# A change to a kernel

A Trainium2 kernel in raw Bass. Each change is traced through the code before it is run; then its result is given, and at the end why.

## The inputs

From the reference program:

~~~python
kernel_name = 'mk_prb_d1_jaxref_r8_3b4b7d'
~~~

The reference program's inputs, by name, type and shape:

~~~text
L0_attn_x: float32 [16, 512, 128]
L0_attn_Wq: float32 [128, 128]
L0_attn_bq: float32 [128]
L0_attn_Wk: float32 [128, 128]
L0_attn_bk: float32 [128]
L0_attn_Wv: float32 [128, 128]
L0_attn_bv: float32 [128]
L0_attn_Wo: float32 [128, 128]
L0_attn_bo: float32 [128]
L0_ffn_gate_w: float32 [32, 128]
L0_ffn_gate_bias: float32 [32]
L0_ffn_expert_gate: float32 [32, 64, 128]
L0_ffn_expert_up: float32 [32, 64, 128]
L0_ffn_expert_down: float32 [32, 128, 64]
L0_ffn_shared_gate: float32 [128, 128]
L0_ffn_shared_up: float32 [128, 128]
L0_ffn_shared_down: float32 [128, 128]
~~~

## The kernel

This version passes the check below. Parts that the changes do not touch are left out, as marked.

~~~python
from contextlib import ExitStack
import numpy as np
import concourse.bass as bass
from concourse import mybir
F32 = mybir.dt.float32
F32R = mybir.dt.float32r
ALU = mybir.AluOpType
ACT = mybir.ActivationFunctionType
AX = mybir.AxisListType
P = 128
B, S, D = 16, 512, 128
TILES = S // P
HEADS, DH = 16, 8
PER, GROUPS = 4, 4
E, I = 32, 64
N_GROUP, TOP_K = 4, 8
PER_GROUP = E // N_GROUP
ROUTED_SCALING = 2.5
EPS = 1e-5
PAIRS = E // 2
UNITS = PAIRS + 1
NEVER = -3e38
PREP_INPUTS, PREP_LOGITS, PREP_WEIGHTS = 5, 8, 15
C_IDENT = 0
C_NEG_W = C_IDENT + P
C_NEG_Q = C_NEG_W + 1
C_NEG_K = C_NEG_Q + 1
C_NEG_AUX = C_NEG_K + 1
C_RANK = C_NEG_AUX + 1
C_POW = C_RANK + TILES * N_GROUP
C_MASK_Q = C_POW + TILES
C_MASK_K = C_MASK_Q + P
C_AUX = C_MASK_K + P
C_END = C_AUX + S
def expert_phase(nc, t, dram):
    with ExitStack() as ctx:
        def sb(name, shape, dt=F32):
            return ctx.enter_context(nc.sbuf_tensor(name, shape, dt))
        def psum(name, shape):
            return ctx.enter_context(nc.psum_tensor(name, shape, F32))
        def sem(name):
            return ctx.enter_context(nc.semaphore(name))
        x_rows, xt_hi, xt_lo, const = t["x_rows"], t["xt_hi"], t["xt_lo"], t["const"]
        ident = const[:, C_IDENT:C_IDENT + P]
        WIDE = PAIRS * P
# ... lines 46 to 48 left out
        wd = sb("wd", [P, UNITS, D])
# ... lines 50 to 63 left out
        TG = TILES * N_GROUP
# ... lines 65 to 80 left out
        wt_round = sb("wt_round", [2 * E, S], F32R)
        wt = sb("wt", [2 * E, S], F32R)
        silu = [sb(f"silu{n}", [P, S]) for n in range(2)]
        hidden = sb("hidden", [P, S])
        weighted = [sb(f"weighted{n}", [P, S]) for n in range(2)]
        ffn_t = sb("ffn_t", [D, S])
        gate_ps = [psum(f"gate_ps{n}", [P, S]) for n in range(2)]
        up_ps = [psum(f"up_ps{n}", [P, S]) for n in range(2)]
        spread_ps = [psum(f"spread_ps{n}", [P, S]) for n in range(2)]
        ffn_ps = psum("ffn_ps", [P, S])
        prep_ps = psum("prep_ps", [P, S])
        x_in = [sem("x_in0"), sem("x_in1")]
# ... lines 93 to 96 left out
        zeroed = sem("zeroed")
# ... lines 98 to 104 left out
        step = sem("step")
        prep_full, prep_free = sem("prep_full"), sem("prep_free")
        gate_full, gate_free = sem("gate_full"), sem("gate_free")
        up_full, up_free = sem("up_full"), sem("up_free")
        spread_full, spread_free = sem("spread_full"), sem("spread_free")
        ffn_free = sem("ffn_free")
        weighted_full, weighted_free = sem("weighted_full"), sem("weighted_free")
        PREP_USES = 4
        W_EARLY = 4
        block = ctx.enter_context(nc.Block())
        @block.sync
        def _(sp):
            sp.dma_start(const[:, :], dram["const"]).then_inc(const_in, 16)
            for b in range(2):
                at = slice(b * TILES, (b + 1) * TILES)
                sp.dma_start(x_rows[:, at, :], dram["x"][:, at, :]).then_inc(x_in[b], 16)
            sp.dma_start(gate_w[:, :], dram["gate_w"]).then_inc(small_in, 16)
            sp.dma_start(gate_b[:, :, :], dram["gate_b"]).then_inc(small_in, 16)
            sp.dma_start(bo[:, :], dram["bo"]).then_inc(small_in, 16)
            sp.dma_start(wg_raw[:, :], dram["wg"]).then_inc(wg_in, 16)
            sp.dma_start(wu_raw[:, :], dram["wu"]).then_inc(wu_in, 16)
            sp.dma_start(wd[:, :, :], dram["wd"]).then_inc(wd_in, 16)
            sp.wait_ge(w_split, 1)
            sp.dma_start(pick_raw, dram["pick"]).then_inc(pick_in, 16)
            with sp.Fori(1, B // 2) as it:
                for half in range(2):
                    sp.wait_ge(x_in[half], it * 16)
                    at = bass.ds((it * 2 + half) * TILES, TILES)
                    sp.dma_start(x_rows[:, at, :], dram["x"][:, at, :]).then_inc(x_in[half], 16)
            sp.wait_ge(x_in[0], B // 2 * 16)
            sp.dma_start(x_rows[:, B * TILES:, :], dram["x"][:, 0:TILES, :]).then_inc(x_in[0], 16)
        @block.gpsimd
        def _(pool):
            for d in range(3):
                pool.memset(beats[d][:, :, :], 0.0).then_inc(zeroed, 1)
            pool.wait_ge(const_in, 16)
            def inverse_deviation(count):
                pool.wait_ge(has_var, count)
                pool.tensor_tensor(rstd[:, :], var_eps[:, :], const[:, C_POW:C_POW + TILES], ALU.pow).then_inc(has_rstd, 1)
            inverse_deviation(1)
            with pool.Fori(0, B) as b:
                inverse_deviation(b + 2)
        @block.scalar
        def _(act):
            act.sem_inc(gate_free, 2)
            act.sem_inc(ffn_free, 1)
            def copy_inputs(n, splits):
                if splits is not None:
                    act.wait_ge(has_xt, splits)
                act.wait_ge(prep_full, n)
                act.copy(xt_raw[:, :], prep_ps[:, :]).then_inc(prep_free, 1)
            def gate_tanh(n):
                act.wait_ge(prep_full, n)
                act.activation(th[:, :, :].rearrange("p t e -> p (t e)"), prep_ps[:, 0:TILES * E], ACT.Tanh, scale=0.5).then_inc(prep_free, 1)
            def round_weights(n):
                act.wait_ge(prep_full, n)
                act.copy(wt_round[:, :], prep_ps[0:2 * E, :]).then_inc(has_wt_round, 1)
            copy_inputs(1, None)
            gate_tanh(2)
            act.wait_ge(wg_in, 16)
            act.copy(wg_hi[:, :], wg_raw[:, :]).then_inc(w_rounded, 1)
            act.wait_ge(wu_in, 16)
            act.copy(wu_hi[:, :], wu_raw[:, :]).then_inc(w_rounded, 1)
            act.wait_ge(small_in, 48)
            act.wait_ge(pick_in, 16)
            act.copy(pick[:, :, :].rearrange("p a b -> p (a b)"), pick_raw).then_inc(picked, 1)
            round_weights(3)
            def finish_ffn(b):
                act.wait_ge(weighted_free, (b + 1) * UNITS + 2)
                act.wait_ge(prep_free, b * PREP_USES + W_EARLY + 1)
                act.activation(ffn_t[:, :], ffn_ps[:, :], ACT.Identity, bias=bo[:, 0:1]).then_inc(ffn_free, 1)
            with act.Fori(0, B // 2) as it:
                for half in range(2):
                    b = it * 2 + half
                    uses = b * PREP_USES + W_EARLY
                    for u in range(UNITS):
                        k = half * UNITS + u
                        done = it * (2 * UNITS) + k
                        act.wait_ge(gate_full, done + 1)
                        act.wait_ge(up_free, done + 1)
                        act.activation(silu[k % 2][:, :], gate_ps[k % 2][:, :], ACT.Silu).then_inc(gate_free, 1)
                        if k == UNITS:
                            finish_ffn(it * 2)
                        if u == PREP_INPUTS:
                            copy_inputs(uses + 1, b + 1)
                        if u == PREP_LOGITS:
                            gate_tanh(uses + 2)
                        if u == PREP_WEIGHTS:
                            round_weights(uses + 3)
                finish_ffn(it * 2 + 1)
        @block.vector
        def _(dve):
            V = nc.vector
            dve.sem_inc(prep_free, 1)
            dve.sem_inc(up_free, 2)
            dve.sem_inc(spread_free, 2)
            count = [0, 0]
            def then(instruction):
                instruction.then_inc(step, 1)
                count[1] += 1
                dve.wait_ge(step, count[0] + count[1])
            def variance(b):
                rows = x_rows[:, bass.ds(b * TILES, TILES), :]
                for i in range(TILES):
                    last = V.bn_stats(stats[:, i, :], rows[:, i, :])
                then(last)
                V.memset(spare[:, :], 0.0)
                for i in range(TILES):
                    last = V.bn_aggr(mean_var[:, i, :], stats[:, i, :])
                then(last)
                V.tensor_scalar(var_eps[:, :], mean_var[:, :, 1], EPS, None, ALU.add).then_inc(has_var, 1)
            def normalise(b, n):
                rows = x_rows[:, bass.ds(b * TILES, TILES), :]
                dve.wait_ge(has_rstd, n)
                for i in range(TILES):
                    last = V.tensor_scalar(xn[:, i, :], rows[:, i, :], mean_var[:, i, 0:1], rstd[:, i:i + 1], ALU.subtract, ALU.mult)
                last.then_inc(has_xn, 1)
            def split_inputs(b, n):
                dve.wait_ge(prep_free, n)
                at = bass.ds(b * S, S)
                then(V.tensor_copy(xt_hi[:, at], xt_raw[:, :]))
                V.tensor_tensor(xt_lo[:, at], xt_raw[:, :], xt_hi[:, at].bitcast(F32), ALU.subtract).then_inc(has_xt, 1)
            def grp(a):
                return a[:, :, :].rearrange("p t (g e) -> p (t g) e", g=N_GROUP)
            def group_scores(n):
                dve.wait_ge(prep_free, n)
                then(V.tensor_scalar(scores[:, :, :], th[:, :, :], 0.5, 0.5, ALU.mult, ALU.add))
                then(V.tensor_tensor(choice[:, :, :], scores[:, :, :], gate_b[:, :, :], ALU.add))
                c = grp(choice)
                V.tensor_tensor(hi1[:, :, :], c[:, :, 0:4], c[:, :, 4:8], ALU.max)
                then(V.tensor_tensor(lo1[:, :, :], c[:, :, 0:4], c[:, :, 4:8], ALU.min))
                V.tensor_tensor(hi2[:, :, :], hi1[:, :, 0:2], hi1[:, :, 2:4], ALU.max)
                V.tensor_tensor(lo2a[:, :, :], hi1[:, :, 0:2], hi1[:, :, 2:4], ALU.min)
                then(V.tensor_tensor(lo2b[:, :, :], lo1[:, :, 0:2], lo1[:, :, 2:4], ALU.max))
                then(V.tensor_tensor(lo2[:, :, :], lo2a[:, :, :], lo2b[:, :, :], ALU.max))
                V.tensor_tensor(hi3[:, :], hi2[:, :, 0], hi2[:, :, 1], ALU.max)
                V.tensor_tensor(lo3a[:, :], hi2[:, :, 0], hi2[:, :, 1], ALU.min)
                then(V.tensor_tensor(lo3b[:, :], lo2[:, :, 0], lo2[:, :, 1], ALU.max))
                then(V.tensor_tensor(lo3[:, :], lo3a[:, :], lo3b[:, :], ALU.max))
                then(V.tensor_tensor(group_score[:, :, :].rearrange("p t g -> p (t g)"), hi3[:, :], lo3[:, :], ALU.add))
            def choose_groups():
                g = group_score
                for d in (1, 2, 3):
                    last = V.tensor_tensor(beats[d - 1][:, :, d:N_GROUP], g[:, :, 0:N_GROUP - d], g[:, :, d:N_GROUP], ALU.is_ge)
                then(last)
                for d in (1, 2, 3):
                    last = V.tensor_tensor(net[d - 1][:, :, :], beats[d - 1][:, :, d:N_GROUP + d], beats[d - 1][:, :, 0:N_GROUP], ALU.subtract)
                then(last)
                then(V.tensor_tensor(net[0][:, :, :], net[0][:, :, :], net[1][:, :, :], ALU.add))
                then(V.tensor_tensor(net[0][:, :, :], net[0][:, :, :], net[2][:, :, :], ALU.add))
                rank = const[:, C_RANK:C_RANK + TG].rearrange("p (t g) -> p t g", t=TILES)
                then(V.tensor_tensor(group_on[:, :, :], net[0][:, :, :], rank, ALU.is_ge))
                on = group_on[:, :, :].rearrange("p t g -> p (t g)").unsqueeze(2).to_broadcast([P, TG, PER_GROUP])
                then(V.tensor_tensor(grp(masked), grp(choice), on, ALU.mult))
                then(V.tensor_scalar(masked[:, :, :], masked[:, :, :], 0.0, None, ALU.add))
# ... lines 260 to 269 left out
            def weigh_experts():
                then(V.tensor_reduce(w_sum[:, :], chosen[:, :, :], AX.X, ALU.add))
                then(V.tensor_scalar(w_sum[:, :], w_sum[:, :], 1e-20, None, ALU.add))
                then(V.reciprocal(w_sum[:, :], w_sum[:, :]))
                then(V.tensor_scalar(w_sum[:, :], w_sum[:, :], ROUTED_SCALING, None, ALU.mult))
                over = w_sum[:, :].unsqueeze(2).to_broadcast([P, TILES, E])
                for n in range(2):
                    last = V.tensor_tensor(w_row[:, :, n, :], chosen[:, :, :], over, ALU.mult)
                last.then_inc(has_w_row, 1)
            def split_weights(n):
                dve.wait_ge(has_wt_round, n)
                V.scalar_tensor_tensor(wt[:, :], wt_round[:, :].bitcast(F32), const[0:2 * E, C_NEG_W:C_NEG_W + 1],
                                       prep_ps[0:2 * E, :], ALU.mult, ALU.add).then_inc(prep_free, 1)
            def add_output(b):
                dve.wait_ge(prep_full, (b + 1) * PREP_USES + W_EARLY)
                rows = x_rows[:, bass.ds(b * TILES, TILES), :]
                V.tensor_tensor(rows, prep_ps[:, :].rearrange("p (t d) -> p t d", t=TILES), rows, ALU.add).then_inc(prep_free, 1)
            dve.wait_ge(const_in, 16)
            dve.wait_ge(zeroed, 3)
            dve.wait_ge(x_in[0], 16)
            variance(0)
            normalise(0, 1)
            split_inputs(0, 2)
            dve.wait_ge(small_in, 48)
            group_scores(3)
            choose_groups()
            choose_experts()
# ... lines 297 to 300 left out
            dve.wait_ge(w_rounded, 2)
            V.tensor_tensor(wu_lo[:, :], wu_raw[:, :], wu_hi[:, :].bitcast(F32), ALU.subtract).then_inc(w_split, 1)
            split_weights(1)
            dve.wait_ge(prep_full, 4)
            dve.sem_inc(prep_free, 1)
            with dve.Fori(0, B // 2) as it:
                for half in range(2):
                    b = it * 2 + half
                    uses = b * PREP_USES + W_EARLY
                    count[0] = (b + 1) * steps_each
                    count[1] = 0
                    for u in range(UNITS):
                        k = half * UNITS + u
                        done = it * (2 * UNITS) + k
                        dve.wait_ge(up_full, done + 1)
                        dve.wait_ge(gate_free, done + 3)
                        if u == 0:
                            dve.wait_ge(weighted_free, done + 1)
                            V.tensor_tensor(weighted[k % 2][:, :], up_ps[k % 2][:, :], silu[k % 2][:, :], ALU.mult).then_inc(up_free, 1)
                        else:
                            V.tensor_tensor(hidden[:, :], up_ps[k % 2][:, :], silu[k % 2][:, :], ALU.mult).then_inc(up_free, 1)
                            pair = b * PAIRS + u - 1
                            dve.wait_ge(up_free, done + 3)
                            dve.wait_ge(spread_full, pair + 1)
                            dve.wait_ge(weighted_free, done + 1)
                            V.tensor_tensor(weighted[k % 2][:, :], spread_ps[(u - 1) % 2][:, :], hidden[:, :], ALU.mult).then_inc(spread_free, 1)
                        if k == UNITS + 1:
                            add_output(it * 2)
                        if u == 2:
                            dve.wait_ge(x_in[1 - half], (it + 1 + half) * 16)
                            variance(b + 1)
                        if u == 3:
                            normalise(b + 1, b + 2)
                        if u == PREP_INPUTS + 1:
                            split_inputs(b + 1, uses + 2)
                        if u == PREP_LOGITS + 1:
                            group_scores(uses + 3)
                        if u == PREP_LOGITS + 2:
                            choose_groups()
                        if u == PREP_LOGITS + 3:
                            choose_experts()
                        if u == PREP_LOGITS + 4:
                            weigh_experts()
                    split_weights(b + 2)
                add_output(it * 2 + 1)
            assert count[1] == steps_each
        @block.tensor
        def _(pe):
            pe.sem_inc(weighted_free, 2)
            def transpose_inputs(n, use):
                pe.wait_ge(has_xn, n)
                pe.wait_ge(prep_free, use + 1)
                for i in range(TILES):
                    last = pe.transpose(prep_ps[:, i * P:(i + 1) * P], xn[:, i, :], ident)
                last.then_inc(prep_full, 1)
            def route(use):
                pe.wait_ge(prep_free, use + 1)
                for i in range(TILES):
                    last = pe.matmul(prep_ps[:, i * E:(i + 1) * E], xt_raw[:, i * P:(i + 1) * P], gate_w[:, :], start=True, stop=True)
                last.then_inc(prep_full, 1)
            def transpose_weights(n, use):
                pe.wait_ge(has_w_row, n)
                pe.wait_ge(prep_free, use + 1)
                for i in range(TILES):
                    last = pe.matmul(prep_ps[0:2 * E, i * P:(i + 1) * P], w_row[:, i, :, :].rearrange("p a e -> p (a e)"), ident, start=True, stop=True)
                last.then_inc(prep_full, 1)
            def transpose_output(b):
                pe.wait_ge(ffn_free, b + 2)
                pe.wait_ge(prep_free, (b + 1) * PREP_USES + W_EARLY)
                for i in range(TILES):
                    last = pe.transpose(prep_ps[:, i * P:(i + 1) * P], ffn_t[:, i * P:(i + 1) * P], ident)
                last.then_inc(prep_full, 1)
            def project(out, hi, lo, u, x_hi, x_lo):
                at = slice(u * P, (u + 1) * P)
                pe.matmul(out[:, :], hi[:, at], x_hi, start=True, stop=False)
                pe.matmul(out[:, :], hi[:, at], x_lo, start=False, stop=False)
                return pe.matmul(out[:, :], lo[:, at], x_hi, start=False, stop=True)
            def down(it, k):
                u = k % UNITS
                done = it * (2 * UNITS) + k
                if u == 0:
                    pe.wait_ge(up_free, done + 3)
                    pe.wait_ge(ffn_free, it * 2 + k // UNITS + 1)
                else:
                    pe.wait_ge(spread_free, (it * 2 + k // UNITS) * PAIRS + u + 2)
                pe.matmul(ffn_ps[:, :], wd[:, u, :], weighted[k % 2][:, :], start=u == 0, stop=u == UNITS - 1).then_inc(weighted_free, 1)
            pe.wait_ge(const_in, 16)
            transpose_inputs(1, 0)
            pe.wait_ge(small_in, 48)
            route(1)
            transpose_weights(1, 2)
            pe.wait_ge(prep_free, 4)
            pe.sem_inc(prep_full, 1)
            pe.wait_ge(w_split, 2)
            pe.wait_ge(picked, 1)
            pe.wait_ge(wd_in, 16)
            with pe.Fori(0, B // 2) as it:
                for half in range(2):
                    b = it * 2 + half
                    uses = b * PREP_USES + W_EARLY
                    x_hi, x_lo = xt_hi[:, bass.ds(b * S, S)], xt_lo[:, bass.ds(b * S, S)]
                    pe.wait_ge(has_xt, b + 1)
                    for u in range(UNITS):
                        k = half * UNITS + u
                        done = it * (2 * UNITS) + k
                        pe.wait_ge(gate_free, done + 1)
                        project(gate_ps[k % 2], wg_hi, wg_lo, u, x_hi, x_lo).then_inc(gate_full, 1)
                        if k:
                            down(it, k - 1)
                        if k == UNITS + 1:
                            transpose_output(it * 2)
                        pe.wait_ge(up_free, done + 1)
                        project(up_ps[k % 2], wu_hi, wu_lo, u, x_hi, x_lo).then_inc(up_full, 1)
                        if u:
                            pair = b * PAIRS + u - 1
                            if u == 1:
                                pe.wait_ge(prep_free, uses)
                            pe.wait_ge(spread_free, pair + 1)
                            pe.matmul(spread_ps[(u - 1) % 2][:, :], pick[:, u - 1, :], wt[:, :], start=True, stop=True).then_inc(spread_full, 1)
                        if u == PREP_INPUTS:
                            transpose_inputs(b + 2, uses)
                        if u == PREP_LOGITS:
                            route(uses + 1)
                        if u == PREP_WEIGHTS:
                            transpose_weights(b + 2, uses + 2)
                down(it, 2 * UNITS - 1)
                transpose_output(it * 2 + 1)
def attention_phase(nc, t, dram):
    with ExitStack() as ctx:
        def sb(name, shape, dt=F32):
            return ctx.enter_context(nc.sbuf_tensor(name, shape, dt))
        def psum(name, shape):
            return ctx.enter_context(nc.psum_tensor(name, shape, F32))
        def sem(name):
            return ctx.enter_context(nc.semaphore(name))
        x_rows, xt_hi, xt_lo, const = t["x_rows"], t["xt_hi"], t["xt_lo"], t["const"]
        ident = const[:, C_IDENT:C_IDENT + P]
        GW = GROUPS * P
        wq_raw, wk_raw = sb("wq_raw", [D, GW]), sb("wk_raw", [D, GW])
# ... lines 440 to 462 left out
        divisor = sb("divisor", [P, TILES, PER])
        heads_out = sb("heads_out", [P, TILES, D])
        heads_out_t = sb("heads_out_t", [D, S])
        result = sb("result", [P, TILES, D])
        max_ps = [psum(f"max_ps{n}", [P, 2, S]) for n in range(2)]
        score_ps = [psum(f"score_ps{n}", [P, S]) for n in range(2)]
        sums_ps = psum("sums_ps", [P, S])
        misc_ps = psum("misc_ps", [P, S])
        weights_in = sem("weights_in")
        zeroed = sem("zeroed")
        weights_scaled, aux_summed, aux_rounded = sem("weights_scaled"), sem("aux_summed"), sem("aux_rounded")
        weights_rounded, weights_split = sem("weights_rounded"), sem("weights_split")
# ... lines 475 to 484 left out
        projected, result_full, result_out = sem("projected"), sem("result_full"), sem("result_out")
        MISC_EARLY, MISC_GROUP, MISC_SEQ = 6, 3, 3 * GROUPS + 1
        QB = [3, 2, 1, 0]
        block = ctx.enter_context(nc.Block())
        @block.sync
        def _(sp):
            for dst, name in ((wq_raw, "wq"), (wk_raw, "wk"), (wv_raw, "wv"), (wo, "wo"), (bv, "bv")):
                sp.dma_start(dst[:, :], dram[name]).then_inc(weights_in, 16)
            sp.dma_start(aux_raw[:, :, :], dram["aux_bias"]).then_inc(weights_in, 16)
            sp.dma_start(aux_const[:, :, :], dram["aux_const"]).then_inc(weights_in, 16)
            def load_sequence(b):
                for dst, src in zip(x_seq, (xt_hi, xt_lo)):
                    sp.dma_start(dst[:, :].bitcast(F32), src[:, bass.ds(b * S, S)].bitcast(F32)).then_inc(seq_in, 16)
            load_sequence(0)
            with sp.Fori(0, B) as b:
                sp.wait_ge(misc_full, b * MISC_SEQ + MISC_EARLY + MISC_GROUP + 2)
                load_sequence(b + 1)
                sp.wait_ge(result_full, b + 2)
                sp.dma_start(dram["out"][:, bass.ds(b * TILES, TILES), :], result[:, :, :]).then_inc(result_out, 16)
            sp.wait_ge(result_out, (B + 1) * 16)
            sp.wait_ge(seq_in, (B + 1) * 32)
        @block.gpsimd
        def _(pool):
            pool.memset(max_cols[:, :, :].bitcast(F32), 0.0).then_inc(zeroed, 1)
            pool.memset(values[:, :, :, :], 0.0).then_inc(zeroed, 1)
            pool.wait_ge(zeroed, 2)
            pool.memset(values[:, :, :, DH:DH + 1], 1.0).then_inc(ones_set, 1)
        @block.scalar
        def _(act):
            act.sem_inc(score_free, 2)
            act.wait_ge(weights_in, 7 * 16)
            act.mul(wq_raw[:, :], wq_raw[:, :], DH ** -0.5).then_inc(weights_scaled, 1)
            act.copy(ident_r[:, :], ident)
            act.copy(masks[:, :, :].rearrange("p a b -> p (a b)"), const[:, C_MASK_Q:C_MASK_Q + 2 * P])
            act.copy(aux_rows[:, :], const[0:3, C_AUX:C_AUX + S])
            act.copy(wk[0][:, :], wk_raw[:, :])
            act.copy(wv[0][:, :], wv_raw[:, :])
            act.wait_ge(weights_scaled, 1)
            act.copy(wq[0][:, :], wq_raw[:, :]).then_inc(weights_rounded, 1)
            act.wait_ge(aux_summed, 1)
            act.copy(aux_round[:, :, :], aux_sum[:, :, :]).then_inc(aux_rounded, 1)
            def round_projection(misc):
                act.wait_ge(misc_full, misc + 1)
                act.copy(rounded[:, :], misc_ps[:, :]).then_inc(qk_rounded, 1)
            def move_values(misc):
                act.wait_ge(misc_full, misc + 1)
                act.copy(values[:, :, :, 0:DH], misc_ps[:, :].rearrange("p (t h d) -> p t h d", t=TILES, d=DH)).then_inc(misc_free, 1)
            for n in range(4):
                round_projection(n)
            act.wait_ge(ones_set, 1)
            move_values(5)
            with act.Fori(0, B) as b:
                misc0 = b * MISC_SEQ + MISC_EARLY
                for g in range(GROUPS):
                    n = b * GROUPS + g
                    misc = misc0 + g * MISC_GROUP
                    for i in range(TILES * PER):
                        kb = i // PER
                        cols = S - kb * P
                        if i % PER == 0:
                            act.wait_ge(weights_free, n * TILES + kb + 1)
                        act.wait_ge(score_full, n * (TILES * PER) + i + 1)
                        act.activation(weights[i % (2 * PER)][:, 0:cols], score_ps[i % 2][:, 0:cols], ACT.Exp).then_inc(score_free, 1)
                        if i == 6:
                            round_projection(misc)
                        if i == 10:
                            round_projection(misc + 1)
                    act.wait_ge(weights_free, (n + 1) * TILES + 2)
                    act.copy(sums_t[:, :], sums_ps[:, :]).then_inc(sums_moved, 1)
                act.wait_ge(heads_turned, b + 1)
                act.copy(heads_out_t[:, :], sums_ps[:, :]).then_inc(heads_moved, 1)
                move_values(misc0 + GROUPS * MISC_GROUP)
        @block.vector
        def _(dve):
            V = nc.vector
# ... lines 560 to 565 left out
            V.scalar_tensor_tensor(aux_sum[:, 0, :], aux_raw[:, 0, :], DH ** -0.5, aux_const[:, 0, :], ALU.mult, ALU.add)
            V.tensor_tensor(aux_sum[:, 1, :], aux_raw[:, 1, :], aux_const[:, 1, :], ALU.add).then_inc(aux_summed, 1)
            dve.wait_ge(weights_rounded, 1)
            for raw, (hi, lo) in ((wq_raw, wq), (wk_raw, wk), (wv_raw, wv)):
# ... lines 570 to 572 left out
            V.scalar_tensor_tensor(aux[:, :, :], aux_round[:, :, :].bitcast(F32), const[0:3, C_NEG_AUX:C_NEG_AUX + 1],
                                   aux_sum[:, :, :], ALU.mult, ALU.add).then_inc(weights_split, 1)
            def split_projection(out, neg, n):
                dve.wait_ge(qk_rounded, n + 1)
                V.scalar_tensor_tensor(out[:, :], rounded[:, :].bitcast(F32), const[:, neg:neg + 1],
                                       misc_ps[:, :], ALU.mult, ALU.add).then_inc(misc_free, 1)
            def maximum(g, n, i):
                qb, pair = QB[i // 2], i % 2
                dve.wait_ge(max_full, n * 8 + i + 1)
                V.tensor_reduce(neg_max[g % 2][:, qb, 2 * pair:2 * pair + 2], max_ps[i % 2][:, :, 0:(qb + 1) * P], AX.X, ALU.max, negate=True).then_inc(max_free, 1)
            def split_maxima(g, n):
                cols = max_cols[:, :, :].rearrange("p t (h r) -> p t h r", r=32)
                dve.wait_ge(max_free, n * 8 + 10)
                V.tensor_copy(cols[:, :, :, 28], neg_max[g % 2][:, :, :]).then_inc(max_high, 1)
                dve.wait_ge(max_high, n + 1)
                V.tensor_tensor(cols[:, :, :, 29], neg_max[g % 2][:, :, :], cols[:, :, :, 28].bitcast(F32), ALU.subtract).then_inc(max_split, 1)
            def add_maxima(g, misc):
                dve.wait_ge(misc_full, misc + 1)
                V.tensor_tensor(qm_rows[g][:, :], misc_ps[:, :], q_rows[g][:, :].bitcast(F32), ALU.add).then_inc(misc_free, 1)
            for n in range(4):
                split_projection((q_rows, k_rows)[n % 2][n // 2], (C_NEG_Q, C_NEG_K)[n % 2], n)
            dve.wait_ge(zeroed, 1)
            for i in range(8):
                maximum(0, 0, i)
# ... lines 597 to 600 left out
            with dve.Fori(0, B) as b:
                misc0 = b * MISC_SEQ + MISC_EARLY
                for g in range(GROUPS):
# ... lines 604 to 620 left out
                    out = heads_out[:, :, g * 32:(g + 1) * 32].rearrange("p t (h d) -> p t h d", d=DH)
                    V.tensor_tensor(out, turned[:, :, :, 0:DH], divisor[:, :, :].unsqueeze(3).to_broadcast([P, TILES, PER, DH]), ALU.mult).then_inc(divided, 1)
                dve.wait_ge(projected, b + 1)
                dve.wait_ge(result_out, (b + 1) * 16)
                V.tensor_tensor(result[:, :, :], sums_ps[:, :].rearrange("p (t d) -> p t d", t=TILES),
                                x_rows[:, bass.ds(b * TILES, TILES), :], ALU.add).then_inc(result_full, 1)
        @block.tensor
        def _(pe):
            pe.sem_inc(weights_free, 2)
            def three_passes(out, lhs, rhs):
                pe.matmul(out, lhs[0], rhs[0], start=True, stop=False)
                pe.matmul(out, lhs[0], rhs[1], start=False, stop=False)
                pe.matmul(out, lhs[1], rhs[0], start=False, stop=False)
            def project(w, which, g, misc):
                at = slice(g * P, (g + 1) * P)
                pe.wait_ge(misc_free, misc + 1)
                three_passes(misc_ps[:, :], [w[0][:, at], w[1][:, at]], [x_seq[0][:, :], x_seq[1][:, :]])
                pe.matmul(misc_ps[:, :], aux[:, which, at], aux_rows[:, :], start=False, stop=True).then_inc(misc_full, 1)
            def score(out, lhs, rhs, head, mask, diagonal):
                rows = slice(32 * head, 32 * head + 32)
                pe.matmul(out, lhs[rows, :], rhs[rows, :], start=True, stop=False)
                return pe.matmul(diagonal, ident_r[:, :], masks[:, mask, :], start=False, stop=True)
# ... lines 643 to 651 left out
            def turn_maxima(n, misc):
                pe.wait_ge(max_split, n + 1)
                pe.wait_ge(misc_free, misc + 1)
                for i in range(TILES):
                    last = pe.matmul(misc_ps[:, i * P:(i + 1) * P], max_cols[:, i, :], ident_r[:, :], start=True, stop=True)
                last.then_inc(misc_full, 1)
# ... lines 658 to 665 left out
            def multiply(g, n, kb):
                pe.wait_ge(score_free, n * (TILES * PER) + (kb + 1) * PER + 2)
                for j in range(PER):
                    last = pe.matmul(sums_ps[32 * j:32 * j + 32, kb * P:], values[:, kb, g * PER + j, :],
                                     weights[(kb * PER + j) % (2 * PER)][:, 0:S - kb * P], start=kb == 0, stop=kb == TILES - 1)
                last.then_inc(weights_free, 1)
# ... lines 672 to 684 left out
            with pe.Fori(0, B) as b:
                misc0 = b * MISC_SEQ + MISC_EARLY
                for g in range(GROUPS):
                    n = b * GROUPS + g
                    misc = misc0 + g * MISC_GROUP
                    pe.wait_ge(misc_free, misc if g == 0 else misc + 1)
                    for i in range(TILES * PER):
                        kb, j = i // PER, i % PER
# ... lines 693 to 695 left out
                        if j == 1 and kb:
                            if kb == 1:
                                pe.wait_ge(divided, n + 1)
                                if g == 0:
                                    pe.wait_ge(result_full, b + 1)
                                    pe.wait_ge(misc_free, misc + 1)
                            multiply(g, n, kb - 1)
# ... lines 703 to 729 left out
def constants():
# ... lines 731 to 738 left out
    c[:, C_RANK:C_RANK + TILES * N_GROUP] = 2 - np.tile(np.arange(N_GROUP), TILES)
# ... lines 740 to 745 left out
def attention_constants():
# ... lines 747 to 757 left out
    k[0:2, :, 28:30] = 1
    return c.reshape(3, 2, HEADS * 32)
def program(nc, dram, phases=2):
    with ExitStack() as ctx:
        def sb(name, shape, dt=F32):
            return ctx.enter_context(nc.sbuf_tensor(name, shape, dt))
        t = {
            "x_rows": sb("x_rows", [P, (B + 1) * TILES, D]),
            "xt_hi": sb("xt_hi", [P, (B + 1) * S], F32R),
            "xt_lo": sb("xt_lo", [P, (B + 1) * S], F32R),
            "const": sb("const", [P, C_END]),
        }
        expert_phase(nc, t, dram)
        if phases == 2:
            attention_phase(nc, t, dram)
        else:
            with ExitStack() as c2:
                done = c2.enter_context(nc.semaphore("done"))
                block = c2.enter_context(nc.Block())
                @block.sync
                def _(sp):
                    sp.dma_start(dram["out"], t["x_rows"][:, 0:B * TILES, :]).then_inc(done, 16)
                    sp.wait_ge(done, 16)
def layout(a):
    f = {k: np.asarray(v) for k, v in a.items()}
    pair = lambda w, shared: np.concatenate([shared.T, w.transpose(2, 0, 1).reshape(D, E * I)], axis=1)
    down = f["L0_ffn_expert_down"].transpose(0, 2, 1).reshape(PAIRS, P, D).transpose(1, 0, 2)
    pick = np.zeros((2 * E, PAIRS, P), np.float32)
    for e in range(E):
        pick[[e, E + e], e // 2, (e % 2) * I:(e % 2 + 1) * I] = 1
    def padded(w, starts):
        out = np.zeros((w.shape[0], HEADS, 32), np.float32)
        for at in starts:
            out[:, :, at:at + DH] = w.reshape(-1, HEADS, DH)
        return out.reshape(-1, HEADS * 32)
    aux_bias = np.zeros((3, 2, HEADS * 32), np.float32)
    aux_bias[0:2, 0] = padded(f["L0_attn_bq"].reshape(1, D), (4, 12, 20))
    aux_bias[0:2, 1] = padded(f["L0_attn_bk"].reshape(1, D), (4, 12, 20))
    return {
        "x": f["L0_attn_x"].reshape(B * S, D),
        "const": constants(),
        "gate_w": f["L0_ffn_gate_w"].T,
        "gate_b": np.broadcast_to(f["L0_ffn_gate_bias"], (P, TILES, E)),
        "bo": f["L0_attn_bo"].reshape(D, 1),
        "pick": pick.reshape(2 * E, PAIRS * P),
        "wq": padded(f["L0_attn_Wq"].T, (4, 12, 20)),
        "wk": padded(f["L0_attn_Wk"].T, (4, 12, 20)),
        "wv": f["L0_attn_Wv"].T,
        "wo": f["L0_attn_Wo"].T,
        "bv": f["L0_attn_bv"].reshape(1, D),
        "aux_bias": aux_bias,
        "aux_const": attention_constants(),
        "wg": pair(f["L0_ffn_expert_gate"], f["L0_ffn_shared_gate"]),
        "wu": pair(f["L0_ffn_expert_up"], f["L0_ffn_shared_up"]),
        "wd": np.concatenate([f["L0_ffn_shared_down"].T[:, None, :], down], axis=1),
    }
def build(nc, arrays, phases=2):
    dram = {n: nc.dram_tensor("in_" + n, a.shape, mybir.dt.from_np(a.dtype), kind="ExternalInput").ap() for n, a in arrays.items()}
    dram["x"] = dram["x"].rearrange("(n p) d -> p n d", p=P)
    dram["out"] = nc.dram_tensor("out", (B, S, D), F32, kind="ExternalOutput").ap().rearrange("b (n p) d -> p (b n) d", p=P)
    program(nc, dram, phases)
# ... lines 819 to 827 left out
~~~

## The check

Each version is built for the chip and then run in the instruction-level simulator with its race detector on. The run must end, and the outputs must be finite and agree with the reference within bounds. A version can fail by a data race, a semaphore race, a deadlock, NaN or inf, wrong values, a read of memory that it has not written, or a refusal by the build. The simulator fills memory that was never written with NaN and refuses most reads of bytes that still belong to an earlier tile.

## Change 1, to the kernel above

~~~diff
--- before.py
+++ after.py
@@ -21,6 +21,7 @@
 UNITS = PAIRS + 1
 NEVER = -3e38
 PREP_INPUTS, PREP_LOGITS, PREP_WEIGHTS = 5, 8, 15
+FINISH = 3
 C_IDENT = 0
 C_NEG_W = C_IDENT + P
 C_NEG_Q = C_NEG_W + 1
@@ -32,6 +33,8 @@
 C_MASK_K = C_MASK_Q + P
 C_AUX = C_MASK_K + P
 C_END = C_AUX + S
+def rows_of(x_rows, b):
+    return x_rows[:, bass.ds((b + 1) * TILES, TILES), :]
 def expert_phase(nc, t, dram):
     with ExitStack() as ctx:
         def sb(name, shape, dt=F32):
@@ -81,7 +84,7 @@
         wt_round = sb("wt_round", [2 * E, S], F32R)
         wt = sb("wt", [2 * E, S], F32R)
         silu = [sb(f"silu{n}", [P, S]) for n in range(2)]
-        hidden = sb("hidden", [P, S])
+        hidden = [sb("hidden%d" % i, [P, S]) for i in range(2)]
         weighted = [sb(f"weighted{n}", [P, S]) for n in range(2)]
         ffn_t = sb("ffn_t", [D, S])
         gate_ps = [psum(f"gate_ps{n}", [P, S]) for n in range(2)]
@@ -109,15 +112,13 @@
         spread_full, spread_free = sem("spread_full"), sem("spread_free")
         ffn_free = sem("ffn_free")
         weighted_full, weighted_free = sem("weighted_full"), sem("weighted_free")
-        PREP_USES = 4
-        W_EARLY = 4
+        PREP_USES, PREP_EARLY = 4, 3
         block = ctx.enter_context(nc.Block())
         @block.sync
         def _(sp):
             sp.dma_start(const[:, :], dram["const"]).then_inc(const_in, 16)
             for b in range(2):
-                at = slice(b * TILES, (b + 1) * TILES)
-                sp.dma_start(x_rows[:, at, :], dram["x"][:, at, :]).then_inc(x_in[b], 16)
+                sp.dma_start(rows_of(x_rows, b), dram["x"][:, b * TILES:(b + 1) * TILES, :]).then_inc(x_in[b], 16)
             sp.dma_start(gate_w[:, :], dram["gate_w"]).then_inc(small_in, 16)
             sp.dma_start(gate_b[:, :, :], dram["gate_b"]).then_inc(small_in, 16)
             sp.dma_start(bo[:, :], dram["bo"]).then_inc(small_in, 16)
@@ -129,14 +130,17 @@
             with sp.Fori(1, B // 2) as it:
                 for half in range(2):
                     sp.wait_ge(x_in[half], it * 16)
-                    at = bass.ds((it * 2 + half) * TILES, TILES)
-                    sp.dma_start(x_rows[:, at, :], dram["x"][:, at, :]).then_inc(x_in[half], 16)
+                    b = it * 2 + half
+                    sp.dma_start(rows_of(x_rows, b), dram["x"][:, bass.ds(b * TILES, TILES), :]).then_inc(x_in[half], 16)
             sp.wait_ge(x_in[0], B // 2 * 16)
-            sp.dma_start(x_rows[:, B * TILES:, :], dram["x"][:, 0:TILES, :]).then_inc(x_in[0], 16)
+            sp.dma_start(rows_of(x_rows, B), dram["x"][:, 0:TILES, :]).then_inc(x_in[0], 16)
         @block.gpsimd
         def _(pool):
             for d in range(3):
                 pool.memset(beats[d][:, :, :], 0.0).then_inc(zeroed, 1)
+            for n in range(2):
+                pool.memset(weighted[n][:, :], 0.0).then_inc(zeroed, 1)
+            pool.memset(x_rows[:, 0:TILES, :], 0.0).then_inc(zeroed, 1)
             pool.wait_ge(const_in, 16)
             def inverse_deviation(count):
                 pool.wait_ge(has_var, count)
@@ -147,7 +151,6 @@
         @block.scalar
         def _(act):
             act.sem_inc(gate_free, 2)
-            act.sem_inc(ffn_free, 1)
             def copy_inputs(n, splits):
                 if splits is not None:
                     act.wait_ge(has_xt, splits)
@@ -171,27 +174,27 @@
             round_weights(3)
             def finish_ffn(b):
                 act.wait_ge(weighted_free, (b + 1) * UNITS + 2)
-                act.wait_ge(prep_free, b * PREP_USES + W_EARLY + 1)
+                act.wait_ge(prep_free, (b + 1) * PREP_USES + 1)
                 act.activation(ffn_t[:, :], ffn_ps[:, :], ACT.Identity, bias=bo[:, 0:1]).then_inc(ffn_free, 1)
             with act.Fori(0, B // 2) as it:
                 for half in range(2):
                     b = it * 2 + half
-                    uses = b * PREP_USES + W_EARLY
+                    uses = b * PREP_USES + PREP_EARLY
                     for u in range(UNITS):
                         k = half * UNITS + u
                         done = it * (2 * UNITS) + k
                         act.wait_ge(gate_full, done + 1)
                         act.wait_ge(up_free, done + 1)
                         act.activation(silu[k % 2][:, :], gate_ps[k % 2][:, :], ACT.Silu).then_inc(gate_free, 1)
-                        if k == UNITS:
-                            finish_ffn(it * 2)
+                        if u == 1:
+                            finish_ffn(b - 1)
                         if u == PREP_INPUTS:
-                            copy_inputs(uses + 1, b + 1)
+                            copy_inputs(uses + 2, b + 1)
                         if u == PREP_LOGITS:
-                            gate_tanh(uses + 2)
+                            gate_tanh(uses + 3)
                         if u == PREP_WEIGHTS:
-                            round_weights(uses + 3)
-                finish_ffn(it * 2 + 1)
+                            round_weights(uses + 4)
+            finish_ffn(B - 1)
         @block.vector
         def _(dve):
             V = nc.vector
@@ -204,7 +207,7 @@
                 count[1] += 1
                 dve.wait_ge(step, count[0] + count[1])
             def variance(b):
-                rows = x_rows[:, bass.ds(b * TILES, TILES), :]
+                rows = rows_of(x_rows, b)
                 for i in range(TILES):
                     last = V.bn_stats(stats[:, i, :], rows[:, i, :])
                 then(last)
@@ -214,7 +217,7 @@
                 then(last)
                 V.tensor_scalar(var_eps[:, :], mean_var[:, :, 1], EPS, None, ALU.add).then_inc(has_var, 1)
             def normalise(b, n):
-                rows = x_rows[:, bass.ds(b * TILES, TILES), :]
+                rows = rows_of(x_rows, b)
                 dve.wait_ge(has_rstd, n)
                 for i in range(TILES):
                     last = V.tensor_scalar(xn[:, i, :], rows[:, i, :], mean_var[:, i, 0:1], rstd[:, i:i + 1], ALU.subtract, ALU.mult)
@@ -281,11 +284,11 @@
                 V.scalar_tensor_tensor(wt[:, :], wt_round[:, :].bitcast(F32), const[0:2 * E, C_NEG_W:C_NEG_W + 1],
                                        prep_ps[0:2 * E, :], ALU.mult, ALU.add).then_inc(prep_free, 1)
             def add_output(b):
-                dve.wait_ge(prep_full, (b + 1) * PREP_USES + W_EARLY)
-                rows = x_rows[:, bass.ds(b * TILES, TILES), :]
+                dve.wait_ge(prep_full, (b + 1) * PREP_USES + PREP_EARLY + 1)
+                rows = rows_of(x_rows, b)
                 V.tensor_tensor(rows, prep_ps[:, :].rearrange("p (t d) -> p t d", t=TILES), rows, ALU.add).then_inc(prep_free, 1)
             dve.wait_ge(const_in, 16)
-            dve.wait_ge(zeroed, 3)
+            dve.wait_ge(zeroed, 6)
             dve.wait_ge(x_in[0], 16)
             variance(0)
             normalise(0, 1)
@@ -301,12 +304,10 @@
             dve.wait_ge(w_rounded, 2)
             V.tensor_tensor(wu_lo[:, :], wu_raw[:, :], wu_hi[:, :].bitcast(F32), ALU.subtract).then_inc(w_split, 1)
             split_weights(1)
-            dve.wait_ge(prep_full, 4)
-            dve.sem_inc(prep_free, 1)
             with dve.Fori(0, B // 2) as it:
                 for half in range(2):
                     b = it * 2 + half
-                    uses = b * PREP_USES + W_EARLY
+                    uses = b * PREP_USES + PREP_EARLY
                     count[0] = (b + 1) * steps_each
                     count[1] = 0
                     for u in range(UNITS):
@@ -318,23 +319,23 @@
                             dve.wait_ge(weighted_free, done + 1)
                             V.tensor_tensor(weighted[k % 2][:, :], up_ps[k % 2][:, :], silu[k % 2][:, :], ALU.mult).then_inc(up_free, 1)
                         else:
-                            V.tensor_tensor(hidden[:, :], up_ps[k % 2][:, :], silu[k % 2][:, :], ALU.mult).then_inc(up_free, 1)
+                            V.tensor_tensor(hidden[k % 2][:, :], up_ps[k % 2][:, :], silu[k % 2][:, :], ALU.mult).then_inc(up_free, 1)
                             pair = b * PAIRS + u - 1
                             dve.wait_ge(up_free, done + 3)
                             dve.wait_ge(spread_full, pair + 1)
                             dve.wait_ge(weighted_free, done + 1)
-                            V.tensor_tensor(weighted[k % 2][:, :], spread_ps[(u - 1) % 2][:, :], hidden[:, :], ALU.mult).then_inc(spread_free, 1)
-                        if k == UNITS + 1:
-                            add_output(it * 2)
+                            V.tensor_tensor(weighted[k % 2][:, :], spread_ps[(u - 1) % 2][:, :], hidden[k % 2][:, :], ALU.mult).then_inc(spread_free, 1)
+                        if u == FINISH:
+                            add_output(b - 1)
                         if u == 2:
                             dve.wait_ge(x_in[1 - half], (it + 1 + half) * 16)
                             variance(b + 1)
                         if u == 3:
                             normalise(b + 1, b + 2)
                         if u == PREP_INPUTS + 1:
-                            split_inputs(b + 1, uses + 2)
+                            split_inputs(b + 1, uses + 3)
                         if u == PREP_LOGITS + 1:
-                            group_scores(uses + 3)
+                            group_scores(uses + 4)
                         if u == PREP_LOGITS + 2:
                             choose_groups()
                         if u == PREP_LOGITS + 3:
@@ -342,11 +343,10 @@
                         if u == PREP_LOGITS + 4:
                             weigh_experts()
                     split_weights(b + 2)
-                add_output(it * 2 + 1)
+            add_output(B - 1)
             assert count[1] == steps_each
         @block.tensor
         def _(pe):
-            pe.sem_inc(weighted_free, 2)
             def transpose_inputs(n, use):
                 pe.wait_ge(has_xn, n)
                 pe.wait_ge(prep_free, use + 1)
@@ -366,7 +366,7 @@
                 last.then_inc(prep_full, 1)
             def transpose_output(b):
                 pe.wait_ge(ffn_free, b + 2)
-                pe.wait_ge(prep_free, (b + 1) * PREP_USES + W_EARLY)
+                pe.wait_ge(prep_free, (b + 1) * PREP_USES + PREP_EARLY + 1)
                 for i in range(TILES):
                     last = pe.transpose(prep_ps[:, i * P:(i + 1) * P], ffn_t[:, i * P:(i + 1) * P], ident)
                 last.then_inc(prep_full, 1)
@@ -375,29 +375,27 @@
                 pe.matmul(out[:, :], hi[:, at], x_hi, start=True, stop=False)
                 pe.matmul(out[:, :], hi[:, at], x_lo, start=False, stop=False)
                 return pe.matmul(out[:, :], lo[:, at], x_hi, start=False, stop=True)
-            def down(it, k):
-                u = k % UNITS
-                done = it * (2 * UNITS) + k
+            def down(b, u, slot):
                 if u == 0:
-                    pe.wait_ge(up_free, done + 3)
-                    pe.wait_ge(ffn_free, it * 2 + k // UNITS + 1)
+                    pe.wait_ge(up_free, b * UNITS + 3)
+                    pe.wait_ge(ffn_free, b + 1)
                 else:
-                    pe.wait_ge(spread_free, (it * 2 + k // UNITS) * PAIRS + u + 2)
-                pe.matmul(ffn_ps[:, :], wd[:, u, :], weighted[k % 2][:, :], start=u == 0, stop=u == UNITS - 1).then_inc(weighted_free, 1)
+                    pe.wait_ge(spread_free, b * PAIRS + u + 2)
+                pe.matmul(ffn_ps[:, :], wd[:, u, :], weighted[slot][:, :], start=u == 0, stop=u == UNITS - 1).then_inc(weighted_free, 1)
             pe.wait_ge(const_in, 16)
             transpose_inputs(1, 0)
             pe.wait_ge(small_in, 48)
             route(1)
             transpose_weights(1, 2)
-            pe.wait_ge(prep_free, 4)
-            pe.sem_inc(prep_full, 1)
             pe.wait_ge(w_split, 2)
             pe.wait_ge(picked, 1)
             pe.wait_ge(wd_in, 16)
+            pe.wait_ge(zeroed, 6)
+            pe.matmul(ffn_ps[:, :], wd[:, 0, :], weighted[0][:, :], start=True, stop=False)
             with pe.Fori(0, B // 2) as it:
                 for half in range(2):
                     b = it * 2 + half
-                    uses = b * PREP_USES + W_EARLY
+                    uses = b * PREP_USES + PREP_EARLY
                     x_hi, x_lo = xt_hi[:, bass.ds(b * S, S)], xt_lo[:, bass.ds(b * S, S)]
                     pe.wait_ge(has_xt, b + 1)
                     for u in range(UNITS):
@@ -405,26 +403,29 @@
                         done = it * (2 * UNITS) + k
                         pe.wait_ge(gate_free, done + 1)
                         project(gate_ps[k % 2], wg_hi, wg_lo, u, x_hi, x_lo).then_inc(gate_full, 1)
-                        if k:
-                            down(it, k - 1)
-                        if k == UNITS + 1:
-                            transpose_output(it * 2)
+                        if u < 2:
+                            down(b - 1, UNITS - 2 + u, k % 2)
+                        else:
+                            down(b, u - 2, k % 2)
+                        if u == FINISH:
+                            transpose_output(b - 1)
                         pe.wait_ge(up_free, done + 1)
                         project(up_ps[k % 2], wu_hi, wu_lo, u, x_hi, x_lo).then_inc(up_full, 1)
                         if u:
                             pair = b * PAIRS + u - 1
                             if u == 1:
-                                pe.wait_ge(prep_free, uses)
+                                pe.wait_ge(prep_free, uses + 1)
                             pe.wait_ge(spread_free, pair + 1)
                             pe.matmul(spread_ps[(u - 1) % 2][:, :], pick[:, u - 1, :], wt[:, :], start=True, stop=True).then_inc(spread_full, 1)
                         if u == PREP_INPUTS:
-                            transpose_inputs(b + 2, uses)
+                            transpose_inputs(b + 2, uses + 1)
                         if u == PREP_LOGITS:
-                            route(uses + 1)
+                            route(uses + 2)
                         if u == PREP_WEIGHTS:
-                            transpose_weights(b + 2, uses + 2)
-                down(it, 2 * UNITS - 1)
-                transpose_output(it * 2 + 1)
+                            transpose_weights(b + 2, uses + 3)
+            down(B - 1, UNITS - 2, 0)
+            down(B - 1, UNITS - 1, 1)
+            transpose_output(B - 1)
 def attention_phase(nc, t, dram):
     with ExitStack() as ctx:
         def sb(name, shape, dt=F32):
@@ -463,7 +464,7 @@
         divisor = sb("divisor", [P, TILES, PER])
         heads_out = sb("heads_out", [P, TILES, D])
         heads_out_t = sb("heads_out_t", [D, S])
-        result = sb("result", [P, TILES, D])
+        result = wq_raw[:, :].rearrange("p (t d) -> p t d", t=TILES)
         max_ps = [psum(f"max_ps{n}", [P, 2, S]) for n in range(2)]
         score_ps = [psum(f"score_ps{n}", [P, S]) for n in range(2)]
         sums_ps = psum("sums_ps", [P, S])
@@ -500,7 +501,7 @@
                 sp.wait_ge(misc_full, b * MISC_SEQ + MISC_EARLY + MISC_GROUP + 2)
                 load_sequence(b + 1)
                 sp.wait_ge(result_full, b + 2)
-                sp.dma_start(dram["out"][:, bass.ds(b * TILES, TILES), :], result[:, :, :]).then_inc(result_out, 16)
+                sp.dma_start(dram["out"][:, bass.ds(b * TILES, TILES), :], result).then_inc(result_out, 16)
             sp.wait_ge(result_out, (B + 1) * 16)
             sp.wait_ge(seq_in, (B + 1) * 32)
         @block.gpsimd
@@ -622,8 +623,8 @@
                     V.tensor_tensor(out, turned[:, :, :, 0:DH], divisor[:, :, :].unsqueeze(3).to_broadcast([P, TILES, PER, DH]), ALU.mult).then_inc(divided, 1)
                 dve.wait_ge(projected, b + 1)
                 dve.wait_ge(result_out, (b + 1) * 16)
-                V.tensor_tensor(result[:, :, :], sums_ps[:, :].rearrange("p (t d) -> p t d", t=TILES),
-                                x_rows[:, bass.ds(b * TILES, TILES), :], ALU.add).then_inc(result_full, 1)
+                V.tensor_tensor(result, sums_ps[:, :].rearrange("p (t d) -> p t d", t=TILES),
+                                rows_of(x_rows, b), ALU.add).then_inc(result_full, 1)
         @block.tensor
         def _(pe):
             pe.sem_inc(weights_free, 2)
@@ -762,7 +763,7 @@
         def sb(name, shape, dt=F32):
             return ctx.enter_context(nc.sbuf_tensor(name, shape, dt))
         t = {
-            "x_rows": sb("x_rows", [P, (B + 1) * TILES, D]),
+            "x_rows": sb("x_rows", [P, (B + 2) * TILES, D]),
             "xt_hi": sb("xt_hi", [P, (B + 1) * S], F32R),
             "xt_lo": sb("xt_lo", [P, (B + 1) * S], F32R),
             "const": sb("const", [P, C_END]),
@@ -776,7 +777,7 @@
                 block = c2.enter_context(nc.Block())
                 @block.sync
                 def _(sp):
-                    sp.dma_start(dram["out"], t["x_rows"][:, 0:B * TILES, :]).then_inc(done, 16)
+                    sp.dma_start(dram["out"], t["x_rows"][:, TILES:(B + 1) * TILES, :]).then_inc(done, 16)
                     sp.wait_ge(done, 16)
 def layout(a):
     f = {k: np.asarray(v) for k, v in a.items()}
~~~

### Trace

1. Hunks in order.
- `FINISH = 3`, and `rows_of` shifts `x_rows` by one block of TILES.
- `hidden` becomes two [P, S] buffers.
- `W_EARLY = 4` becomes `PREP_EARLY = 3`.
- SP loads x through `rows_of`.
- Pool adds three memsets (both `weighted`, block 0 of `x_rows`), so `zeroed` reaches 6.
- ScalarE drops its `ffn_free` seed; `finish_ffn(b - 1)` runs at u == 1, and the last one after the loop.
- VectorE shifts its prep indices, drops the dummy prep use, and runs `add_output(b - 1)` at u == 3.
- TensorE drops the `weighted_free` seed and dummy prep use, adds a prelude matmul into `ffn_ps`, runs `down` two units late, and moves `transpose_output`.
- Attention: `result` becomes a view of `wq_raw`; the residual read uses `rows_of`.
- `x_rows` grows to (B + 2) * TILES rows; the phases == 1 store is shifted.

2. Block indices. `rows_of(x_rows, b)` starts at (b+1)*4. x block 0 lands at rows 4..7, block 15 at 64..67, and the extra block 16 at 68..71; the allocation has 72 rows. `add_output(-1)` uses rows 0..3, which Pool writes and VectorE awaits with `dve.wait_ge(zeroed, 6)`. All printed users of x rows, including attention's residual, go through the helper. The shift is consistent.

3. Does `weighted_free` start right without its seed? VectorE at step k waits for done+1. TensorE at k=0 runs `down(-1, 15, 0)` after waiting `spread_free >= -16+17 = 1`; VectorE seeded 2. At k=1 it runs `down(-1, 16, 1)`, waiting for 2. So after step k the count is k+1, which is what VectorE waits for. Both downs precede the up projection that VectorE also needs, so no cycle arises there. Both slots were memset and TensorE waits `zeroed` 6, so the reads are of zeros.

4. Slots. Unit u's product is written at step k in slot k%2 and read by `down` at step k+2, the same parity. Across the half boundary: half=1, u=0 has k=17, slot 1, and unit 15 was k=15, slot 1. Across trips: k=0, slot 0, and unit 15 of the odd sequence was k=32, slot 0. The tail uses slots 0 and 1 for k=32 and 33. VectorE's overwrite at step k waits for count k+1, which includes the `down` of step k that reads the old product. The prelude's read of slot 0 comes earlier on TensorE, whose matmuls the Trainium skill says complete in program order. Closed.

5. Producer waits of `down`. Unit 0 of b waits `up_free >= b*17+3`; step b*17 brings the count to 2+b*17+1. Unit u waits `spread_free >= b*16+u+2`, exactly its own product. For b=15, unit 16: 240+18=258=2+256. All match.

6. `ffn_ps`. The prelude has `start=True`, then units 15 and 16 of sequence -1 add zeros with `start=False`, so no stale accumulation enters: the Trainium skill's PSUM page has the group's first matmul clear the has_written bits and overwrite. `finish_ffn(b-1)` waits `weighted_free >= b*17+2`: for b=0 that is 2, after both dummy downs; for b=1, 19, after step k=18. Next, `down(b, 0)` at u=2 waits `ffn_free >= b+1`, and `finish_ffn(-1)` gives the first increment. So ScalarE's read and TensorE's restart on that bank are ordered. The last: `finish_ffn(15)` waits 274, and there are 272+2 downs.

7. Is ScalarE able to reach `finish_ffn` in time? At b=0 it does silu 0, silu 1, then finish. TensorE step 2 needs `gate_free` 3 (silu 0), `up_free` 3 (VectorE step 0) and `ffn_free` 1. VectorE step 0 needs `gate_free` 3 and `up_full` 1; step 1 needs `gate_free` 4, given by silu 1, and `spread_full` 1 from TensorE step 1. ScalarE's finish needs only TensorE steps 0 and 1. Nothing points forward, so the start proceeds.

8. Prep counting. VectorE seeds `prep_free` 1; copy, tanh and split make it 4, and `prep_full` is 3. In sequence b=0: `transpose_output(-1)` waits 4 and `prep_full` becomes 4; `add_output(-1)` waits 0+3+1=4 and frees 5. `transpose_inputs(2, 4)` waits 5, full 5; `copy_inputs(5, 1)`, free 6; `split_inputs(1, 6)`. `route(5)` waits 6, full 6; `gate_tanh(6)`, free 7; `group_scores(7)`. `transpose_weights(2, 6)` waits 7, full 7; `round_weights(7)`; split frees 8. Sequence 1 begins with a wait for 8. Matched. At the end: `transpose_output(15)` waits 68 = 4+64, and `add_output(15)` waits 68 = 3+64+1.

9. `wt` before spread: u == 1 waits `uses + 1`, 4 at b=0 and 8 at b=1, exactly `split_weights`. `ffn_t` reuse: `finish_ffn(b-1)` waits b*4+1; at b=1 that is 5, reached after `add_output(-1)`, which follows the transpose that read `ffn_t`. Closed without a race.

10. Does moving `add_output` block step 3? TensorE issues `transpose_output` before the up projection of step 3, waiting only for `ffn_free` b+1 and `prep_free` b*4+4. VectorE step 3 needs that projection and then adds. `split_weights` was done before step 0, and `finish_ffn` precedes ScalarE step 2. No cycle. `normalise(b + 1, ...)`, after the add, touches other rows, and the `step` count is unaffected because the add does not call `then`.

11. `hidden`: write and read use k%2 with the existing `up_free >= done+3` wait between them. The overwrite comes at k+2, after `weighted_free` at step k+1 has covered earlier products. The second buffer adds room rather than hazard.

12. `zeroed`: six increments all from Pool, and every printed expert wait asks for the full 6, so no mixture can satisfy it early. `weighted`, written by VectorE, is behind that wait too.

13. `result` over `wq_raw`: [128, 512] fp32 viewed as [128, 4, 128], equal size. `act.mul` and the copy read `wq_raw` before `weights_rounded`, which VectorE awaits; the split subtraction is on VectorE itself, ahead of its `weights_split` increment. VectorE first writes `result` after `projected`, which depends on projections from the split weights. Later writes wait `result_out`, so the output DMA's read is covered. The lines seeding `result_full` and `result_out` are left out (near 560).

14. Space. Attention: `x_rows` +2048, `result` -2048, net 0 bytes per partition. Expert: +2048 for `x_rows`, +2048 for `hidden`, 4 KiB in all. Many small tiles are in left-out lines, so the full total cannot be formed. The large printed ones are `x_rows` 36864, `xt_hi`/`xt_lo` 69632, `const` 3680, `wd` 8704, and wt/silu/hidden/weighted/`ffn_t` 18432, or 137312. Six gate/up arrays at 17*128*4 each would add 52224, and `pick` 8192: 197728 against about 212992 usable. Room of about 15 KB remains for `xt_raw`, `xn` and the small routing tiles; it is fairly tight, but no printed line shows an overflow.

15. Operands and values. Pool's memsets are on SBUF; the prelude matmul is fp32 on both sides into one bank; `add_output(-1)` yields finite rows from `bo` that nothing uses. Index expressions in b - 1 resolve to nonnegative waits and offsets.

16. Forecast: no count fails. The riskiest new access is the first `down` pair reading `weighted` and adding into `ffn_ps`; `pe.wait_ge(zeroed, 6)` with the `start=True` prelude closes it. The residual doubt is expert SBUF space. A pass is expected.

Verdict before the run: it passes the check (chance of passing: 87 in 100).

### Result

The version passed the check.

## Why change 1 passed

A near version was refused by the build:

~~~text
AssertionError: ran out of SBUF while allocating tensor result (dt.float32[128, 4, 128]); need 2048B, have 64B (base=229280, top=229344)
  line 819, in build: program(nc, dram, phases)
  line 773, in program: attention_phase(nc, t, dram)
  line 467, in attention_phase: result = sb("result", [P, TILES, D])
  line 432, in sb: return ctx.enter_context(nc.sbuf_tensor(name, shape, dt))
~~~

From that version to this one (the hunks that bear on the fault; 2 others are left out):

~~~diff
--- before.py
+++ after.py
@@ -465,5 +465,5 @@
         heads_out = sb("heads_out", [P, TILES, D])
         heads_out_t = sb("heads_out_t", [D, S])
-        result = sb("result", [P, TILES, D])
+        result = wq_raw[:, :].rearrange("p (t d) -> p t d", t=TILES)
         max_ps = [psum(f"max_ps{n}", [P, 2, S]) for n in range(2)]
         score_ps = [psum(f"score_ps{n}", [P, S]) for n in range(2)]
@@ -502,5 +502,5 @@
                 load_sequence(b + 1)
                 sp.wait_ge(result_full, b + 2)
-                sp.dma_start(dram["out"][:, bass.ds(b * TILES, TILES), :], result[:, :, :]).then_inc(result_out, 16)
+                sp.dma_start(dram["out"][:, bass.ds(b * TILES, TILES), :], result).then_inc(result_out, 16)
             sp.wait_ge(result_out, (B + 1) * 16)
             sp.wait_ge(seq_in, (B + 1) * 32)
@@ -624,5 +624,5 @@
                 dve.wait_ge(projected, b + 1)
                 dve.wait_ge(result_out, (b + 1) * 16)
-                V.tensor_tensor(result[:, :, :], sums_ps[:, :].rearrange("p (t d) -> p t d", t=TILES),
+                V.tensor_tensor(result, sums_ps[:, :].rearrange("p (t d) -> p t d", t=TILES),
                                 rows_of(x_rows, b), ALU.add).then_inc(result_full, 1)
         @block.tensor
~~~

The place that refused the near version is SBUF in the attention phase. `x_rows` grows from `(B + 1) * TILES` to `(B + 2) * TILES` blocks, 4 * 128 * 4 = 2048 bytes per partition, and stays allocated through both phases.

The near version kept `sb("result", [P, TILES, D])`. Its message says `need 2048B, have 64B`. Without the growth, 64 + 2048 = 2112 bytes would have stood free there, so the earlier kernel's `result` fitted with 64 to spare.

The passing version allocates nothing: `result = wq_raw[:, :].rearrange("p (t d) -> p t d", t=TILES)` is the same 512 fp32 per partition. The deciding rule, that live tensors must fit below the allocator's top, comes from the message.

The reuse is ordered in the printed code. `act.mul` and the copy of `wq_raw` finish before `weights_rounded`, which VectorE awaits; the split loop over `wq_raw` is VectorE's own, and VectorE's later wait for its own `max_high` increment covers it; the loop's write waits for `projected` and `result_out`. The lines that seed `result_full` and `result_out` are left out.

`hidden` is released with the expert phase's ExitStack, so its second buffer does not bear on this refusal. Whether the near version had one `hidden` or two is not printed, and a single one under the two-unit lag was not run.

On a chip. No chip run of this version is shown, and a pass in the simulator leaves that open.

The trace in hindsight. The forecast was right. Step 14's "net 0 bytes per partition" for attention, with step 13's ordering, decides it, but step 16 names the first `down` pair as riskiest and leaves the doubt on expert space; the near run points to attention.

Step 11 gives too weak a ground in "after `weighted_free` at step k+1 has covered earlier products": that wait, k+2, covers products only to k-1, while `hidden[k % 2]` is read for product k. The `up_full` wait at step k+2 orders it, since that step's `down` waits for product k.

Step 14's six arrays are a guess on left-out lines. Its 212992 follows the skill page; the message prints top 229344, without showing where allocation starts. The pass settles the expert-space doubt.

Step 2 is too broad in "All printed users of x rows" going through the helper: the `phases` == 1 store slices `t["x_rows"][:, TILES:(B + 1) * TILES, :]` itself, with the same shift.

To carry over. When a tensor that lives through several phases grows, check the room left in each phase; where a buffer is aliased to pay for it, check equal size and that every old reader finishes before the first new write.
